# Retuning how many 256-token halves of the shared expert run ahead of the routed-expert block loop

A Trainium2 kernel in raw Bass, reviewed for correctness before it was run.

## The reference

~~~python
import numpy as np
import jax
import jax.numpy as jnp
def _softmax(x, axis=-1):
    return jax.nn.softmax(x, axis=axis)
def _gelu(x):
    return jax.nn.gelu(x, approximate=True)
def _silu(x):
    return jax.nn.silu(x)
def _sigmoid(x):
    return jax.nn.sigmoid(x)
def _layernorm(x, axis=-1, eps=1e-05):
    m = jnp.mean(x, axis=axis, keepdims=True)
    v = jnp.var(x, axis=axis, keepdims=True)
    return (x - m) / jnp.sqrt(v + eps)
def _scatter_add(tgt, idx, src, axis=0):
    return tgt.at[idx].add(src)
def _segment_sum(src, seg, n):
    return jax.ops.segment_sum(src, seg, n)
kernel_name = 'mk_seq_preln_d1_jaxref_r8_9956cf'
def setup_inputs(seed: int=0):
    np.random.seed(seed)
    _w = jnp.asarray
    def _L0_attn_setup():
        import jax, jax.numpy as jnp
        import numpy as np
        NUM_HEADS = 16
        EPS = 1e-06
        def _split_heads(t, h):
            b, s, d = t.shape
            return t.reshape(b, s, h, d // h).transpose(0, 2, 1, 3)
        key = jax.random.key(seed)
        ks = jax.random.split(key, 6)
        b, s, d = (4, 512, 128)
        scale = 1.0 / np.sqrt(d)
        return {'x': jax.random.normal(ks[0], (b, s, d), dtype=jnp.float32), 'wq': jax.random.normal(ks[1], (d, d), dtype=jnp.float32) * scale, 'wk': jax.random.normal(ks[2], (d, d), dtype=jnp.float32) * scale, 'wv': jax.random.normal(ks[3], (d, d), dtype=jnp.float32) * scale, 'wo': jax.random.normal(ks[4], (d, d), dtype=jnp.float32) * scale, 'bo': jnp.zeros((d,), dtype=jnp.float32)}
    _L0_attn_in = _L0_attn_setup()
    def _L0_ffn_setup():
        import jax, jax.numpy as jnp
        import numpy as np
        D_MODEL = 128
        N_EXPERTS = 16
        TOP_K = 2
        EXPERT_DIM = 128
        SHARED_DIM = 256
        B, T = (2, 128)
        key = jax.random.key(seed)
        ks = jax.random.split(key, 7)
        std = 0.02
        return {'x': jax.random.normal(ks[0], (B, T, D_MODEL), dtype=jnp.float32), 'router_w': jax.random.normal(ks[1], (N_EXPERTS, D_MODEL), dtype=jnp.float32) * std, 'gate_up_w': jax.random.normal(ks[2], (N_EXPERTS, D_MODEL, 2 * EXPERT_DIM), dtype=jnp.float32) * std, 'down_w': jax.random.normal(ks[3], (N_EXPERTS, EXPERT_DIM, D_MODEL), dtype=jnp.float32) * std, 'shared_gate_w': jax.random.normal(ks[4], (SHARED_DIM, D_MODEL), dtype=jnp.float32) * std, 'shared_up_w': jax.random.normal(ks[5], (SHARED_DIM, D_MODEL), dtype=jnp.float32) * std, 'shared_down_w': jax.random.normal(ks[6], (D_MODEL, SHARED_DIM), dtype=jnp.float32) * std}
    _L0_ffn_in = _L0_ffn_setup()
    _d = {'L0_attn_x': _L0_attn_in['x'], 'L0_attn_wq': _L0_attn_in['wq'], 'L0_attn_wk': _L0_attn_in['wk'], 'L0_attn_wv': _L0_attn_in['wv'], 'L0_attn_wo': _L0_attn_in['wo'], 'L0_attn_bo': _L0_attn_in['bo'], 'L0_ffn_router_w': _L0_ffn_in['router_w'], 'L0_ffn_gate_up_w': _L0_ffn_in['gate_up_w'], 'L0_ffn_down_w': _L0_ffn_in['down_w'], 'L0_ffn_shared_gate_w': _L0_ffn_in['shared_gate_w'], 'L0_ffn_shared_up_w': _L0_ffn_in['shared_up_w'], 'L0_ffn_shared_down_w': _L0_ffn_in['shared_down_w']}
    _x0 = _d['L0_attn_x']
    _d['L0_attn_x'] = jax.random.normal(jax.random.fold_in(jax.random.key(seed), 1), (16, 256, 128), dtype=_x0.dtype)
    del _x0
    return _d
def reference(L0_attn_x, L0_attn_wq, L0_attn_wk, L0_attn_wv, L0_attn_wo, L0_attn_bo, L0_ffn_router_w, L0_ffn_gate_up_w, L0_ffn_down_w, L0_ffn_shared_gate_w, L0_ffn_shared_up_w, L0_ffn_shared_down_w):
    def _L0_attn_ref(x, wq, wk, wv, wo, bo):
        import jax, jax.numpy as jnp
        import numpy as np
        NUM_HEADS = 16
        EPS = 1e-06
        def _split_heads(t, h):
            b, s, d = t.shape
            return t.reshape(b, s, h, d // h).transpose(0, 2, 1, 3)
        h = NUM_HEADS
        q = _split_heads(x @ wq.T, h)
        k = _split_heads(x @ wk.T, h)
        v = _split_heads(x @ wv.T, h)
        qf = jax.nn.elu(q) + 1.0
        kf = jax.nn.elu(k) + 1.0
        k_sum = jnp.sum(kf, axis=-2)
        denom = jnp.sum(qf * k_sum[:, :, None, :], axis=-1, keepdims=True) + EPS
        kv = jnp.einsum('bhsd,bhse->bhde', kf, v)
        q_kv = jnp.einsum('bhsd,bhde->bhse', qf, kv)
        out = q_kv / denom
        b, _, s, dh = out.shape
        out = out.transpose(0, 2, 1, 3).reshape(b, s, h * dh)
        return out @ wo.T + bo
    def _L0_ffn_ref(x, router_w, gate_up_w, down_w, shared_gate_w, shared_up_w, shared_down_w):
        import jax, jax.numpy as jnp
        import numpy as np
        D_MODEL = 128
        N_EXPERTS = 16
        TOP_K = 2
        EXPERT_DIM = 128
        SHARED_DIM = 256
        B, T = (2, 128)
        Bb, Tt, C = x.shape
        N = Bb * Tt
        E = gate_up_w.shape[0]
        logits = jnp.einsum('btc,ec->bte', x, router_w)
        top_vals, top_idx = jax.lax.top_k(logits, TOP_K)
        gates = jax.nn.sigmoid(top_vals)
        xf = x.reshape(N, C)
        sel = top_idx.reshape(N, TOP_K)
        gw = gates.reshape(N, TOP_K)
        w_full = jnp.zeros((N, E), dtype=x.dtype).at[jnp.arange(N)[:, None], sel].add(gw)
        gu = jnp.einsum('nc,ech->neh', xf, gate_up_w)
        gate, up = jnp.split(gu, 2, axis=-1)
        h = jax.nn.silu(gate) * up
        out_all = jnp.einsum('neh,ehc->nec', h, down_w)
        moe = jnp.einsum('ne,nec->nc', w_full, out_all).reshape(Bb, Tt, C)
        sg = jnp.einsum('btc,sc->bts', x, shared_gate_w)
        su = jnp.einsum('btc,sc->bts', x, shared_up_w)
        shared = jnp.einsum('bts,cs->btc', jax.nn.silu(sg) * su, shared_down_w)
        return moe + shared
    x = L0_attn_x
    x = x + _L0_attn_ref(_layernorm(x, axis=-1), L0_attn_wq, L0_attn_wk, L0_attn_wv, L0_attn_wo, L0_attn_bo)
    x = x + _L0_ffn_ref(_layernorm(x, axis=-1), L0_ffn_router_w, L0_ffn_gate_up_w, L0_ffn_down_w, L0_ffn_shared_gate_w, L0_ffn_shared_up_w, L0_ffn_shared_down_w)
    return x
_drawn_inputs = setup_inputs
def setup_inputs(seed=0):
    import zlib
    import numpy as np
    out = dict(_drawn_inputs(seed))
    spreads = {'L0_attn_bo': (0.0, 0.1)}
    factors = {'L0_attn_wq': 3.425,
     'L0_ffn_router_w': 8.0,
     'L0_ffn_gate_up_w': 8.0,
     'L0_ffn_down_w': 8.0,
     'L0_ffn_shared_gate_w': 6.899,
     'L0_ffn_shared_up_w': 6.837,
     'L0_ffn_shared_down_w': 6.81}
    for name, (base, spread) in spreads.items():
        noise = np.random.default_rng([zlib.crc32(name.encode()), seed]).standard_normal(out[name].shape)
        drawn = base * np.exp(spread * noise) if base else spread * noise
        out[name] = jnp.asarray(drawn.astype(out[name].dtype))
    for name, factor in factors.items():
        out[name] = (out[name] * factor).astype(out[name].dtype)
    return out
~~~

## The kernel before

This version passed the check below.

Parts that the change does not touch are left out, as marked.

~~~python
import concourse.bass as bass
from concourse import mybir
from contextlib import ExitStack
P = 128
D = 128
HEADS = 16
HD = D // HEADS
BATCHES, SEQ = 16, 256
TOKENS = BATCHES * SEQ
EXPERTS, TOP_K = 16, 2
EXP_DIM = 128
SHARED = 256
LN_EPS, ATT_EPS = 1e-5, 1e-6
QUAD = 4
QTOK = QUAD * P
NQ = TOKENS // QTOK
SPQ = QTOK // SEQ
RK = D + HEADS
REGION = TOKENS + P
REGION_BLOCKS = REGION // P
ROW = D + 2
SKIP = 1 << 20
PAIRS = TOP_K * TOKENS
MAX_BLOCKS = PAIRS // P + EXPERTS - 1
BODY = 16
TURNS = -(-MAX_BLOCKS // BODY)
BLOCKS = TURNS * BODY
HALF = 2 * P
HALVES = TOKENS // HALF
AHEAD = 5
AFTER = AHEAD + TURNS
ACT_PADS = 6
LATER = 2
LEAD = 4
C_IDENT, C_TRI, C_MASK = 0, P, 2 * P
C_IOTA = C_MASK + RK
C_BASE = C_IOTA + EXPERTS
C_SLOT = C_BASE + EXPERTS
C_CUM = C_SLOT + 1
C_ALL = C_CUM + 2 * EXPERTS
W_Q, W_KV, W_O, W_R = 0, D, 3 * D, 4 * D
W_ALL = 4 * D + EXPERTS
F_EXP = 2 * EXP_DIM + D
F_SG = EXPERTS * F_EXP
F_SU = F_SG + SHARED
F_SD = F_SU + SHARED
F_ALL = F_SD + SHARED // P * D
def preln_block(nc, x, w_att, bo, w_ffn, consts, tokid, out):
    F32, BF16 = mybir.dt.float32, mybir.dt.bfloat16
    U32, I32 = mybir.dt.uint32, mybir.dt.int32
    ALU, ACT, AX = mybir.AluOpType, mybir.ActivationFunctionType, mybir.AxisListType
    x_v = x.rearrange("(q b p j) c -> q p b (j c)", b=SPQ, p=P, j=2)
    out_v = out.rearrange("(q b p j) c -> q p b (j c)", b=SPQ, p=P, j=2)
    with ExitStack() as ctx:
        def sb(name, shape, dt=F32):
            return ctx.enter_context(nc.sbuf_tensor(name, shape, dt))
        def pb(name, shape):
            return ctx.enter_context(nc.psum_tensor(name, shape, F32))
        def sem(name):
            return ctx.enter_context(nc.semaphore(name))
        routed = nc.dram_tensor("routed", ((EXPERTS + 1) * REGION, ROW), F32, kind="Internal").ap()
        results = nc.dram_tensor("results", (PAIRS, D), F32, kind="Internal").ap()
        res_v = results.rearrange("(k q b p j) c -> k q p b (j c)", k=TOP_K, b=SPQ, p=P, j=2)
        X = sb("X", [P, NQ * QTOK])
        X1 = sb("X1", [P, NQ * QTOK])
        ZT = sb("ZT", [P, NQ * QTOK])
        WA = sb("WA", [P, W_ALL])
        WF = sb("WF", [P, F_ALL])
        CN = sb("CN", [P, C_ALL])
        TOK = sb("TOK", [P, NQ * QUAD * TOP_K], U32)
        bo_row = sb("bo_row", [1, D])
        bo_all = sb("bo_all", [P, D])
        ones_row = sb("ones_row", [1, P])
        ones = sb("ones", [P, P], BF16)
        tri = sb("tri", [P, P], BF16)
        eps = sb("eps", [P, 1])
        ident = CN[:, C_IDENT:C_IDENT + P]
        a_stat = sb("a_stat", [P, NQ * QUAD, 6])
        a_mv = sb("a_mv", [P, NQ * QUAD, 2])
        a_rs = sb("a_rs", [P, 6, NQ * QUAD])
        XN = sb("XN", [P, 2, QUAD, D])
        XNT = sb("XNT", [P, 2, QTOK])
        rq = sb("rq", [P, QTOK])
        eq = sb("eq", [P, QTOK])
        rk = sb("rk", [P, QUAD, D])
        ek = sb("ek", [P, QUAD, D])
        QF = sb("QF", [P, 2, QTOK])
        KF = sb("KF", [P, 2, QUAD, D])
        V = sb("V", [P, 2, QUAD, D + 4])
        KV = sb("KV", [P, SPQ, RK])
        den = sb("den", [P, QUAD, HEADS])
        rden = sb("rden", [P, QUAD, HEADS])
        att = sb("att", [P, QUAD, D])
        attT = sb("attT", [P, QTOK])
        c_stat = sb("c_stat", [P, QUAD, 6])
        c_mv = sb("c_mv", [P, QUAD, 2])
        c_rs = sb("c_rs", [P, 6, QUAD])
        Z = sb("Z", [P, 2, QUAD, TOP_K, ROW])
        zT = sb("zT", [P, QTOK])
        top = sb("top", [P, QUAD, 8])
        top_i = sb("top_i", [P, QUAD, 8], U32)
        onehot = sb("onehot", [P, QUAD, TOP_K, EXPERTS])
        chosen = sb("chosen", [P, QUAD, EXPERTS], BF16)
        chosen_q = sb("chosen_q", [P, EXPERTS], BF16)
        chosen_all = sb("chosen_all", [P, EXPERTS], BF16)
        slot = sb("slot", [P, QUAD, EXPERTS])
        slot_k = sb("slot_k", [P, QUAD, TOP_K, EXPERTS])
        ROWS = sb("ROWS", [P, 2, QUAD, TOP_K], U32)
        gate_e = sb("gate_e", [P, QUAD, TOP_K])
        gate_1 = sb("gate_1", [P, QUAD, TOP_K])
        pad = sb("pad", [P, ROW])
        pad_at = sb("pad_at", [1, EXPERTS], I32)
        nb_a = sb("nb_a", [EXPERTS, P], I32)
        nb_b = sb("nb_b", [EXPERTS, P], I32)
        nb = sb("nb", [EXPERTS, P])
        before = sb("before", [P, EXPERTS])
        before_nb = sb("before_nb", [P, EXPERTS])
        blk = sb("blk", [P, 8])
        table_f = sb("table_f", [P, 2])
        table_b = sb("table_b", [1, LEAD + P], I32)
        table_e = sb("table_e", [1, LEAD + P], I32)
        XS = sb("XS", [P, BODY, ROW])
        Y = sb("Y", [P, BODY, D])
        xhT = sb("xhT", [P, 2, 2, P])
        sg = sb("sg", [P, 2, EXP_DIM])
        h = sb("h", [P, 2, EXP_DIM])
        sh_s = sb("sh_s", [P, 2 * HALF])
        sh_h = sb("sh_h", [P, 2 * HALF])
        YL = sb("YL", [P, NQ, TOP_K, QTOK])
        ysum = sb("ysum", [P, 2, QTOK])
        pT = pb("pT", [P, 512])
        pQ = pb("pQ", [P, 512])
        pKVN = pb("pKVN", [P, QUAD, 256])
        pKV = pb("pKV", [P, 2, 256])
        pN = pb("pN", [P, QUAD, 256])
        pZ = pb("pZ", [P, 512])
        pO = pN[:, 0:2, :].rearrange("p a c -> p (a c)")
        pAT = pKV[:, :, :].rearrange("p a c -> p (a c)")
        pL = pZ[:, 0:QUAD * EXPERTS].rearrange("p (t e) -> p t e", e=EXPERTS)
        pR = pZ[:, 128:128 + QUAD * EXPERTS].rearrange("p (t e) -> p t e", e=EXPERTS)
        pXH = pT[:, 0:2 * P].rearrange("p (a c) -> p a c", a=2)
        pGU = [pQ, pZ]
        pY = pKVN[:, 0, 0:D]
        pSG = [pKVN[:, 2:4, :].rearrange("p a c -> p (a c)"), pQ]
        pSU = [pN[:, 0:2, :].rearrange("p a c -> p (a c)"), pN[:, 2:4, :].rearrange("p a c -> p (a c)")]
        pSD = pAT[:, 0:2 * D]
        s_cn, s_tok, s_wa, s_wf = sem("s_cn"), sem("s_tok"), sem("s_wa"), sem("s_wf")
        waited = sem("waited")
        s_x = sem("s_x")
        s_ones, s_tri, s_bo, s_bo_all = sem("s_ones"), sem("s_tri"), sem("s_bo"), sem("s_bo_all")
        s_xb = sem("s_xb")
        a_stats, a_aggr, a_rstd, a_norm = sem("a_stats"), sem("a_aggr"), sem("a_rstd"), sem("a_norm")
        a_ln, a_y, a_n1, a_n2 = sem("a_ln"), sem("a_y"), sem("a_n1"), sem("a_n2")
        a_shift = sem("a_shift")
        c_ln, c_y, c_n1, c_n2 = sem("c_ln"), sem("c_y"), sem("c_n1"), sem("c_n2")
        a_T, a_xT, a_q, a_kv = sem("a_T"), sem("a_xT"), sem("a_q"), sem("a_kv")
        a_rk, a_ek, a_rq, a_eq, a_v = sem("a_rk"), sem("a_ek"), sem("a_rq"), sem("a_eq"), sem("a_v")
        a_kf, a_qf = sem("a_kf"), sem("a_qf")
        b_kv, b_mask1, b_mask, b_num = sem("b_kv"), sem("b_mask1"), sem("b_mask"), sem("b_num")
        b_den, b_rden, b_att = sem("b_den"), sem("b_rden"), sem("b_att")
        b_T, b_aT, b_wo = sem("b_T"), sem("b_aT"), sem("b_wo")
        c_x1, c_stats, c_aggr, c_rstd = sem("c_x1"), sem("c_stats"), sem("c_aggr"), sem("c_rstd")
        c_z, c_zdup, c_T, c_zT, c_zT2 = sem("c_z"), sem("c_zdup"), sem("c_T"), sem("c_zT"), sem("c_zT2")
        c_lg, c_top, c_idx = sem("c_lg"), sem("c_top"), sem("c_idx")
        c_oh, c_ch, c_rank, c_chq, c_cha = sem("c_oh"), sem("c_ch"), sem("c_rank"), sem("c_chq"), sem("c_cha")
        c_slot, c_slotk, c_rows = sem("c_slot"), sem("c_slotk"), sem("c_rows")
        c_ge, c_g1, c_pay = sem("c_ge"), sem("c_g1"), sem("c_pay")
        scat = [sem("scat0"), sem("scat1")]
        t_cnt, t_nba, t_nbb, t_nb, t_cum = sem("t_cnt"), sem("t_nba"), sem("t_nbb"), sem("t_nb"), sem("t_cum")
        t_v, t_tab, t_row, t_table, t_pad, t_pads = (sem("t_v"), sem("t_tab"), sem("t_row"),
                                                     sem("t_table"), sem("t_pad"), sem("t_pads"))
        xs = [sem(f"xs{j}") for j in range(BODY)]
        ysc = [sem(f"ysc{j}") for j in range(BODY)]
        s_T, s_xhT, s_gu, s_silu, s_h = sem("s_T"), sem("s_xhT"), sem("s_gu"), sem("s_silu"), sem("s_h")
        s_D, s_y = sem("s_D"), sem("s_y")
        h_gu, h_silu, h_h, h_d, h_add = sem("h_gu"), sem("h_silu"), sem("h_h"), sem("h_d"), sem("h_add")
        yl = [sem(f"yl{q}") for q in range(NQ)]
        c_sum, c_out, s_out = sem("c_sum"), sem("c_out"), sem("s_out")
        def wait(eng, semaphore, count):
            if not isinstance(count, int) or count > 0:
                eng.wait_ge(semaphore, count)
        def quad(t, q):
            return t[:, bass.ds(q * QTOK, QTOK)]
        def steps(eng, step):
            for s in range(4):
                step(s, s % 2)
            with eng.Fori(0, 1) as it:
                for u in range(2):
                    step(it * 2 + (4 + u), (4 + u) % 2)
            for s in range(6, NQ + 3):
                step(s, s % 2)
        def unit(u):
            return range(u * QUAD, (u + 1) * QUAD) if u < 2 else range((2 * u - 2) * QUAD, 2 * u * QUAD)
        def stats(s):
            return isinstance(s, int) and 0 < 2 * s < NQ
        def wait_apart(eng, semaphore, count):
            eng.wait_ge(semaphore, count)
            eng.sem_inc(waited, 1)
        def has(s, lag):
            return not isinstance(s, int) or 0 <= s - lag < NQ
        def values(eng, row, start, count, most):
            return nc.values_load_multi_w_load_instructions(
                row[0:1, bass.ds(start, count)], engines=(eng.engine,), min_val=0, max_val=most,
                skip_runtime_bounds_check_because="the table is clamped where it is made")[1]
        def pads(eng, first, count):
            for at in values(eng, pad_at, first, count, EXPERTS * REGION - P):
                eng.dma_start(routed[bass.ds(at, P), :], pad[:, :]).then_inc(t_pads, 16)
        block = ctx.enter_context(nc.Block())
        @block.sync
        def _(sp):
            sp.dma_start(quad(X, 0).rearrange("p (b f) -> p b f", b=SPQ), x_v[0]).then_inc(s_x, 16)
            sp.dma_start(bo_row[0:1, :], bo).then_inc(s_bo, 16)
            sp.wait_ge(s_x, 16)
            with sp.Fori(1, NQ) as q:
                sp.dma_start(quad(X, q).rearrange("p (b f) -> p b f", b=SPQ),
                             x_v[bass.ds(q, 1)].rearrange("o p b f -> (o p) b f")).then_inc(s_x, 16)
                wait_apart(sp, s_x, q * 16 + 16)
            sp.dma_start(WF[:, :], w_ffn).then_inc(s_wf, 16)
            sp.wait_ge(t_pad, 2)
            pads(sp, 0, EXPERTS - ACT_PADS)
            sp.dma_start(routed[EXPERTS * REGION:EXPERTS * REGION + P, :], pad[:, :]).then_inc(t_pads, 16)
            sp.wait_ge(t_pads, 16 * (EXPERTS + 1))
            for s_ in scat:
                sp.wait_ge(s_, 16 * QUAD * TOP_K * NQ // 2)
            sp.wait_ge(t_table, 2)
            def load(it):
                at = values(sp, table_b, it * BODY + LEAD, BODY, EXPERTS * REGION_BLOCKS)
                for j in range(BODY):
                    wait(sp, ysc[j], it * 16)
                    sp.dma_start(XS[:, j, :], routed[bass.ds(at[j] * P, P), :]).then_inc(xs[j], 16)
# ... lines 231 to 277 left out
        def _(act):
# ... lines 279 to 364 left out
            act.wait_ge(t_pad, 2)
            for i in range(1, AHEAD):
                if i <= ACT_PADS // 2:
                    pads(act, EXPERTS - ACT_PADS + 2 * (i - 1), 2)
                shared(i, i % 2)
            def body(it, first):
                for j in range(BODY):
                    n = it * BODY + j
                    if j == 5:
                        shared(it + AHEAD)
                    if not (first and j < 1):
                        silu(n - 1, (j - 1) % BODY)
# ... lines 377 to 387 left out
        def _(dve):
# ... lines 389 to 620 left out
            shared_add(0)
            for i in range(1, AHEAD):
                if i + 1 < AHEAD:
                    shared_h(i + 1, (i + 1) % 2)
                shared_add(i)
            def body(it, first):
                for j in range(BODY):
                    n = it * BODY + j
                    if j == 6:
                        shared_h(it + AHEAD)
                    if j == 9:
                        shared_add(it + AHEAD)
                    transposed(n, j, hid=not (first and j < 3))
                    if not (first and j < 2):
# ... lines 635 to 656 left out
        def _(pe):
# ... lines 658 to 786 left out
            def body(it, first):
                w = values(pe, table_e, it * BODY, BODY + LEAD, (EXPERTS - 1) * F_EXP)
                for j in range(BODY):
                    n = it * BODY + j
                    if 1 <= j <= 4:
                        shared_gu_part(it + AHEAD, j - 1)
                    if 7 <= j <= 8:
                        shared_d_part(it + AHEAD, j - 7)
                    transposes(n, it, j, hid=not (first and j < 3))
                    if not (first and j < 1):
# ... lines 797 to 815 left out
            shared_d(0)
            for i in range(1, AHEAD):
                if i + 1 < AHEAD:
                    shared_gu(i + 1)
                shared_d(i)
# ... lines 821 to 838 left out
def kernel(L0_attn_x, L0_attn_wq, L0_attn_wk, L0_attn_wv, L0_attn_wo, L0_attn_bo, L0_ffn_router_w,
# ... lines 840 to 875 left out
    args = [nc.dram_tensor(n, a.shape, mybir.dt.from_np(a.dtype), kind="ExternalInput").ap() for n, a in arrays.items()]
    out = nc.dram_tensor("out", (TOKENS, D), mybir.dt.float32, kind="ExternalOutput").ap()
# ... lines 878 to 881 left out
~~~

## The change

The kernel interleaves the shared expert, in 16 halves of 256 tokens, with the loop over routed blocks. `AHEAD` halves run before the loop, one runs in each of its `TURNS` trips, and the rest run from `AFTER` on. Lowering `AHEAD` from 5 to 3 lets the routed loop start sooner and moves two halves of shared-expert work behind it. `AFTER` follows from `AHEAD`, so the split of the work adjusts itself.

~~~diff
--- before.py
+++ after.py
@@ -26,9 +26,9 @@
 TURNS = -(-MAX_BLOCKS // BODY)
 BLOCKS = TURNS * BODY
 HALF = 2 * P
 HALVES = TOKENS // HALF
-AHEAD = 5
+AHEAD = 3
 AFTER = AHEAD + TURNS
 ACT_PADS = 6
 LATER = 2
 LEAD = 4
~~~

## The check

The check is the build for the chip, then a run in the instruction-level simulator with its race detector on. The run must end, and the outputs must be finite and agree with the reference within bounds. The ways it can end:

A. it passes
B. a data race: two accesses to the same memory (SBUF, PSUM or DRAM) that nothing orders, a PSUM bank conflict among them
C. a semaphore race: a wait that different increments can meet, or an increment or clear that is not ordered with a wait and can change what the wait sees
D. deadlock or hang: instructions wait on each other for ever, whether the build finds the cycle, the simulator stops, or the run times out
E. NaN or inf turns up in an output or on the way
F. wrong values: finite, but they differ from the reference by more than the check allows
G. a read of memory that was never written or still holds another tile's data, or an access out of bounds
H. the build refuses the kernel: no space, an operand or instruction that the hardware rules do not allow, or a check of the builder such as low-precision accumulation
I. the chip stops the program with an error

## The review, before the run

**Division of the halves.** `MAX_BLOCKS` is 8192/128 + 15 = 79, so `TURNS` is 5 and `BLOCKS` is 80. `HALVES` is 16. Before, halves 0–4 ran ahead, 5–9 in the body and 10–15 after. Now 0–2 run ahead, 3–7 in the body and 8–15 after, assuming the elided tail starts at `AFTER`. Each half is covered once and no index leaves the range.

**PSUM parity.** `pSG` and `pSU` alternate by `i % 2`, and in-body calls use a default. `pSG[1]` is `pQ`, which is also `pGU[0]`. The last half ahead was 4 and is now 2. The first half after was 10 and is now 8. All four are even, so the bank pattern at both boundaries is unchanged.

**Shared-expert handshakes.** PE, ScalarE and VectorE all take their bounds from `AHEAD`: `shared_gu(i + 1)`, `shared(i, i % 2)`, `shared_h(i + 1, (i + 1) % 2)`. In the body they all use `it + AHEAD`. The three engines therefore agree on the half number. Counts derived from that number shift together.

**Padding of the expert regions.** This work rides on the same ScalarE loop:
`for i in range(1, AHEAD):` / `if i <= ACT_PADS // 2:` / `pads(act, EXPERTS - ACT_PADS + 2 * (i - 1), 2)`.
`ACT_PADS` is 6, so the guard admits i = 1, 2, 3.
- With `AHEAD = 5`, i runs 1–4 and the pads go to experts 10–11, 12–13 and 14–15: six DMAs.
- With `AHEAD = 3`, i runs 1–2 and the pads go to experts 10–11 and 12–13: four DMAs. Nothing visible pads experts 14 and 15.

**Count of `t_pads`.** Each pad DMA adds 16.
- SP issues `pads(sp, 0, EXPERTS - ACT_PADS)`, ten DMAs, and one more for the spare region at `EXPERTS * REGION`. That makes 11.
- ScalarE issued 6 before, for 17 DMAs and 272. It now issues 4, for 15 DMAs and 240.
- SP waits with `sp.wait_ge(t_pads, 16 * (EXPERTS + 1))`, which is 272.

The old total met this wait exactly, which leaves no sign of another pad issuer in the elided lines. The new total stops 32 short.

**Consequence.** SP stands at that wait before `load(it)`, so no `XS[:, j, :]` load is issued and no `xs[j]` rises. The routed-block pipeline cannot begin: PE needs the loaded rows for its transposes, and VectorE and ScalarE need PE's results. ScalarE cannot supply the missing pads later, because its pad calls sit only in the finished prologue loop. The engines wait for ever.

**Could something fail earlier?** The attention, router and scatter phases do not use `AHEAD`. The three prologue halves run as the first three of the old five, with the same buffers and order. The changed in-body half numbers come after the blocked loads, so a race there would not be reached first. Tile shapes and allocations are unchanged, so the build has no new reason to refuse. The unwritten tails of experts 14 and 15 in `routed` would be a bad read, but the wait stops SP before any load of them.

**Numerics.** No arithmetic, dtype or layout changes.

**Least trust:** the ScalarE pad loop, whose trip count must be at least `ACT_PADS // 2`, so `AHEAD` must be at least 4, set against SP's fixed wait of 272.

Chances: A 2%, B 1%, C 1%, D 93%, E 0.5%, F 0.5%, G 1%, H 0.5%, I 0.5%.

Forecast: D

## The result

The version deadlocked.

~~~text
DeadlockException: Deadlock detected!
simulate(): machine quiescent with 21 timeline(s) still parked — deadlock:
  core 0 I-1103: parked on SemWait { wait: SyncWait { sync_type: semaphore, id: 215, ant_name: Some("s_gu"), wait_mode: sem_ge_imm, wait_value: Some(1), wait_reg: None }, receive_overhead_ns: 8 }
  core 0 I-1105: parked on DeviceAcquire { device: Engine { engine: Activation, component: WAIT_STAGE }, role: OTHER, parts: DeviceParts { mask: 65535, mode: 0 } }
  core 0 I-1107: parked on DeviceAcquire { device: Engine { engine: Activation, component: WAIT_STAGE }, role: OTHER, parts: DeviceParts { mask: 65535, mode: 0 } }
  core 0 I-155: parked on SemWait { wait: SyncWait { sync_type: semaphore, id: 180, ant_name: Some("t_pads"), wait_mode: sem_ge_imm, wait_value: Some(272), wait_reg: None }, receive_overhead_ns: 0 }
  core 0 I-2114: parked on SemWait { wait: SyncWait { sync_type: semaphore, id: 213, ant_name: Some("s_T"), wait_mode: sem_ge_imm, wait_value: Some(1), wait_reg: None }, receive_overhead_ns: 7 }
  core 0 I-2116: parked on DeviceAcquire { device: Engine { engine: DVE, component: WAIT_STAGE }, role: OTHER, parts: DeviceParts { mask: 65535, mode: 0 } }
  core 0 I-2118: parked on DeviceAcquire { device: Engine { engine: DVE, component: WAIT_STAGE }, role: OTHER, parts: DeviceParts { mask: 65535, mode: 0 } }
  core 0 I-2120: parked on DeviceAcquire { device: Engine { engine: DVE, component: WAIT_STAGE }, role: OTHER, parts: DeviceParts { mask: 65535, mode: 0 } }
  core 0 I-2122: parked on DeviceAcquire { device: Engine { engine: DVE, component: WAIT_STAGE }, role: OTHER, parts: DeviceParts { mask: 65535, mode: 0 } }
  core 0 I-2124: parked on DeviceAcquire { device: Engine { engine: DVE, component: WAIT_STAGE }, role: OTHER, parts: DeviceParts { mask: 65535, mode: 0 } }
  core 0 I-2126: parked on DeviceAcquire { device: Engine { engine: DVE, component: WAIT_STAGE }, role: OTHER, parts: DeviceParts { mask: 65535, mode: 0 } }
  core 0 I-2128: parked on DeviceAcquire { device: Engine { engine: DVE, component: WAIT_STAGE }, role: OTHER, parts: DeviceParts { mask: 65535, mode: 0 } }
  core 0 I-2130: parked on DeviceAcquire { device: Engine { engine: DVE, component: WAIT_STAGE }, role: OTHER, parts: DeviceParts { mask: 65535, mode: 0 } }
  core 0 I-2959: parked on DeviceAcquire { device: Engine { engine: PE, component: WAIT_STAGE }, role: OTHER, parts: DeviceParts { mask: 65535, mode: 0 } }
[cut]
~~~

## The repair

A later version passed the same check. Against the failing version:

~~~diff
--- before.py
+++ after.py
@@ -16,24 +16,24 @@
 NQ = TOKENS // QTOK
 SPQ = QTOK // SEQ
 RK = D + HEADS
 REGION = TOKENS + P
 REGION_BLOCKS = REGION // P
 ROW = D + 2
 SKIP = 1 << 20
 PAIRS = TOP_K * TOKENS
 MAX_BLOCKS = PAIRS // P + EXPERTS - 1
-BODY = 16
+BODY = 20
 TURNS = -(-MAX_BLOCKS // BODY)
 BLOCKS = TURNS * BODY
 HALF = 2 * P
 HALVES = TOKENS // HALF
-AHEAD = 3
+AHEAD = 5
 AFTER = AHEAD + TURNS
 ACT_PADS = 6
 LATER = 2
 LEAD = 4
 C_IDENT, C_TRI, C_MASK = 0, P, 2 * P
 C_IOTA = C_MASK + RK
 C_BASE = C_IOTA + EXPERTS
 C_SLOT = C_BASE + EXPERTS
 C_CUM = C_SLOT + 1
~~~

## Which parts matter

Each of these was run through the same check:

- only the part of the repair at lines 25 to 25 (from `BODY = 16`) of the failing version: deadlocked, as before
- only the part of the repair at lines 30 to 30 (from `AHEAD = 3`) of the failing version: passed the check

## Why

The fault is a number of trips shared by two jobs. On ScalarE the loop `for i in range(1, AHEAD):` runs shared-expert halves and also issues the last pads of the expert regions, under `if i <= ACT_PADS // 2:`. `ACT_PADS` is 6, so the guard is written for i = 1, 2 and 3, with two DMAs in each.

With `AHEAD = 3` the loop stops after i = 2. The calls are `pads(act, 10, 2)` and `pads(act, 12, 2)`. The call for experts 14 and 15 is never emitted.

Each pad DMA adds 16 to `t_pads`. SP issues `EXPERTS - ACT_PADS` = 10 pads and one for the spare region, so 11. ScalarE issues 4. The count ends at 15 × 16 = 240, where the version before reached 17 × 16 = 272.

In code order, the waiter is SP. It has loaded X and WF, passed `sp.wait_ge(t_pad, 2)` and issued its 11 pads. It stands at `sp.wait_ge(t_pads, 16 * (EXPERTS + 1))`, before the `scat` waits, the `t_table` wait and any `load(it)`. The engine that should raise the count is ScalarE, in the short loop just before its routed-block body. That loop is finished and has nothing left to issue.

The tool prints this wait: I-155 is parked on `t_pads` with `wait_value: Some(272)`. The value actually reached is not printed; 240 comes from counting the issuers in the code as printed.

The other parked instructions follow from it. SP loads no `XS[:, j, :]`, so the routed blocks have no input. I-2114 is parked on `s_T` for 1, the first increment, and a row of DVE instructions queues for the wait stage. I-1103 is parked on `s_gu` for 1, with Activation instructions queued likewise. The numbering suggests that I-2114 is VectorE's head and I-1103 ScalarE's, each at its first routed block; the tool names no engine for those two. No semaphore wait of PE is among the lines shown. Its wait is probably the first `xs` wait.

The runs of parts decide the repair. `AHEAD = 5` alone passed. It restores i = 1 to 4, so the guard again admits all three pairs and the count meets 272. That cures the fault rather than silencing the check, because the missing pads are written again. It also gives up the shorter lead, since it is the value of the version before.

`BODY = 20` alone deadlocked as before. It changes `TURNS` from 5 to 4 and leaves `BLOCKS` at 80, but it touches neither the pads nor the wait. It has nothing to do with this fault.

Lowering SP's wait to 240 would let SP pass, but the rows that the missing pads cover for experts 14 and 15 would stay unpadded (not run). Issuing all six pads in a loop of their own, over `ACT_PADS // 2`, would free `AHEAD` from this limit (not run). Whether `AHEAD = 3` is otherwise sound is not settled: the failing run got no routed block through. `AHEAD = 4` would also issue six pads, but the last half before the loop would then be 3, of odd parity, and it was not run.

## On a chip

The kernel would hang on a chip too: SP would wait for a count that no issued DMA can supply, and the run would end in an execution timeout. This rests on the count in the code and on the Trainium skill's "Debugging Trainium Hangs", which lists an unsatisfiable semaphore wait among the causes of kernel hangs; no chip run is shown.

## The review in hindsight

The forecast was right, and the wait it named, 272 on `t_pads`, is the one the tool printed. The deciding step was to unroll `for i in range(1, AHEAD):` under both values and compare the admitted trips with `if i <= ACT_PADS // 2:`. That turned a change of lead into a count of DMAs: 17 before, 15 after.

One inference was a little loose. The review said that the old total "met this wait exactly, which leaves no sign of another pad issuer in the elided lines". A `wait_ge` also passes when the count exceeds its value, so an exact match among the visible issuers makes a further issuer unlikely without excluding one. The deadlock shows that nothing in the elided lines made up the shortfall.

The account of the stall downstream also held: the tool shows `s_T` and `s_gu` parked at their first increment.

## What to carry to other kernels

When a tuning constant sets a loop's trip count, list everything the loop body issues, including work placed there only to fill time. A guard such as `i <= K` inside `range(1, N)` needs N above K, or the last pieces are silently dropped. Then add up the increments to each semaphore across all engines and compare the sum with any wait written from another constant; here 240 stood against 272. If they fall short, restore the missing work before considering a lower wait.
